# A change to a kernel

A Trainium2 kernel in Tile for eight cores. Each change is traced through the code before it is run; then its result is given, and at the end why.

## The inputs

From the reference program:

~~~python
kernel_name = 'mk_conv_seq_d2_conv_nchw256_cc1be4'
~~~

The reference program's inputs, by name, type and shape, before any split over the cores:

~~~text
x: bfloat16 [32, 256, 32, 32]
L0_conv_Wg: bfloat16 [128, 256]
L0_conv_bg: bfloat16 [128]
L0_conv_Wth: bfloat16 [128, 256]
L0_conv_bth: bfloat16 [128]
L0_conv_Wph: bfloat16 [128, 256]
L0_conv_bph: bfloat16 [128]
L0_conv_Ww: bfloat16 [256, 128]
L0_conv_bw: bfloat16 [256]
L0_conv_gamma: bfloat16 [256]
L0_conv_beta: bfloat16 [256]
L1_conv_weights: bfloat16 [256, 256, 3, 3]
L1_conv_gamma: bfloat16 [256]
L1_conv_beta: bfloat16 [256]
~~~

## The kernel

This version passes the check below.

~~~python
import math
import ml_dtypes
import numpy as np
from concourse import mybir
from concourse.libnrt import (
    PhysicalAddress,
    get_dma_mask_from_physical,
    logical_to_physical_core_id,
)
BF16 = mybir.dt.bfloat16
F16 = mybir.dt.float16
F32 = mybir.dt.float32
AF = mybir.ActivationFunctionType
ALU = mybir.AluOpType
ET = mybir.EngineType
AX = mybir.AxisListType
GROUPS = [list(range(8))]
J = 4
HW = 1024
PW = 34
EPS = 1e-5
G = 4
DIRECT = 2
NPIX = 32 * HW
O_X = 0
O_U = 16384
O_YP = 28672
O_ZZ = 36864
O_REC = 53248
O_P = 36864
O_TH = 69632
O_PH = 73728
O_G = 77824
O_YN = 84064
O_SGN = 90112
O_HS = 99328
O_UP = 108544
O_RAW = 117760
O_A = 127232
O_WY = 136576
O_V = 153664
O_YC = 153664
O_ZERO = 157760
def input_shard_spec():
    return {"x": (("core_a", "core_b", "hbm"), None, None, None)}
def kernel(tc, ins, outs):
    nc = tc.nc
    out = outs[0]
    x_in = ins["x"]
    eye = np.eye(128, dtype=np.float32)
    identb_d = nc.inline_tensor(eye.astype(ml_dtypes.bfloat16), name="c_identb")
    with (
        tc.sbuf_pool(name="misc", bufs=1) as misc,
        tc.sbuf_pool(name="main", bufs=1) as main,
    ):
        xt = [main.tile([128, 2, HW], BF16, name=f"x{j}", offset=O_X + j * 4096) for j in range(J)]
        wsm = misc.tile([128, 3, 256], BF16, name="wsm")
        ww = misc.tile([128, 2, 128], BF16, name="ww")
        identb = misc.tile([128, 128], BF16, name="identb")
        identh = misc.tile([128, 128], F16, name="identh")
        vecb = misc.tile([128, 16], BF16, name="vecb")
        vec = misc.tile([128, 16], F32, name="vec")
        raw = [main.tile([128, 2304], BF16, name=f"raw{h}", offset=O_RAW + h * 4608) for h in range(2)]
        def xview(j):
            return x_in[j].rearrange("(k p) h w -> p k (h w)", p=128)
        nc.scalar.dma_start(out=identb[:], in_=identb_d[:, :])
        for i, n in enumerate(("L0_conv_Wth", "L0_conv_Wph", "L0_conv_Wg")):
            nc.scalar.dma_start(out=wsm[:, i, :], in_=ins[n][:, :])
        for k in range(2):
            nc.sync.dma_start(out=xt[0][:, k, :], in_=xview(0)[:, k, :])
        with nc.allow_non_contiguous_dma("small vectors"):
            for c, n in ((0, "L0_conv_bth"), (1, "L0_conv_bph"), (2, "L0_conv_bg")):
                nc.gpsimd.dma_start(out=vecb[:, c : c + 1], in_=ins[n].rearrange("(p o) -> p o", o=1))
        nc.scalar.dma_start(out=ww[:], in_=ins["L0_conv_Ww"].rearrange("(k p) c -> p k c", p=128))
        nc.sync.dma_start(out=xt[1][:], in_=xview(1))
        wv = ins["L1_conv_weights"].rearrange("(k p) i a b -> k p (i a b)", p=128)
        for h in range(2):
            nc.sync.dma_start(out=raw[h][:], in_=wv[h])
        nc.sync.dma_start(out=xt[2][:], in_=xview(2))
        nc.sync.dma_start(out=xt[3][:], in_=xview(3))
        with nc.allow_non_contiguous_dma("small vectors"):
            for c, n in ((4, "L0_conv_gamma"), (6, "L0_conv_beta")):
                nc.sync.dma_start(out=vecb[:, c : c + 2], in_=ins[n].rearrange("(k p) -> p k", p=128))
            for c, n in ((8, "L1_conv_gamma"), (12, "L1_conv_beta")):
                for half in range(2):
                    nc.sync.dma_start(
                        out=vecb[half * 64 : half * 64 + 64, c : c + 4], in_=ins[n].rearrange("(g p) -> p g", p=64)
                    )
        nc.vector.tensor_copy(vec[:, 0:3], vecb[:, 0:3])
        nc.vector.tensor_copy(identh[:], identb[:])
        mhalf = misc.tile([128, 2], F32, name="mhalf")
        nc.gpsimd.memset(mhalf[:], -0.5)
        st1 = misc.tile([128, 2, 8, 6], F32, name="st1")
        mv1 = misc.tile([128, 2, 2], F32, name="mv1")
        rcv1 = misc.tile([128, 8, 4], F32, name="rcv1")
        gl1 = misc.tile([128, 2, 2], F32, name="gl1")
        s1 = misc.tile([128, 2], F32, name="s1")
        t1 = misc.tile([128, 2], F32, name="t1")
        tmp1 = misc.tile([128, 2], F32, name="tmp1")
        nm1 = misc.tile([128, 2], F32, name="nm1")
        asum = misc.tile([128, 2], F32, name="asum")
        asg = misc.tile([128, 4], F32, name="asg")
        en = misc.tile([128, 4], F32, name="en")
        acc = misc.tile([128, G, 12], F32, name="acc")
        nc.gpsimd.memset(acc[:], 0.0)
        rsall = misc.tile([128, J, 8, 1], F32, name="rsall")
        inr = misc.tile([128, 2], F32, name="inr")
        inrb = misc.tile([128, 2], BF16, name="inrb")
        ones = misc.tile([128, 1], BF16, name="ones")
        flag = misc.tile([1, 1], mybir.dt.int32, name="flag")
        nc.gpsimd.memset(ones[:], 1.0)
        W1 = misc.tile([128, 2, 3, 64], BF16, name="W1")
        wT = misc.tile([128, 6, 128], BF16, name="wT")
        wwT = misc.tile([128, 2, 128], BF16, name="wwT")
        wy = [main.tile([128, 2, HW], F16, name=f"wy{j}", offset=O_WY + j * 4096) for j in range(J)]
        U = main.tile([128, 2, 12, 256], BF16, name="U", offset=O_U)
        sgn = [main.tile([128, 9, 256], BF16, name=f"sgn{h}", offset=O_SGN + h * 4608) for h in range(2)]
        hs = [main.tile([128, 9, 256], BF16, name=f"hs{h}", offset=O_HS + h * 4608) for h in range(2)]
        up = [main.tile([128, 2, 3, 256], BF16, name=f"up{h}", offset=O_UP + h * 3072) for h in range(2)]
        e02 = main.tile([128, 2, 3, 256], BF16, name="e02", offset=O_UP + 6144)
        def sign_weights(h, part):
            isl = slice(part * 128, part * 128 + 128)
            nc.scalar.activation(
                sgn[h][:, :, isl].rearrange("p t i -> p i t"),
                raw[h][:].rearrange("p (i t) -> p i t", t=9)[:, isl], AF.Sign,
            )
        def abs_weights(h):
            nc.vector.tensor_reduce(asum[:, h : h + 1], raw[h][:], AX.X, ALU.add, apply_absolute_value=True)
        def prep_weights(h):
            nc.gpsimd.tensor_scalar_mul(hs[h][:], sgn[h][:], 0.5)
            nc.gpsimd.tensor_tensor(e02[:, h], hs[h][:, 0:3], hs[h][:, 6:9], ALU.add)
            nc.gpsimd.tensor_tensor(up[h][:, 0], e02[:, h], hs[h][:, 3:6], ALU.add)
            nc.gpsimd.tensor_tensor(up[h][:, 1], e02[:, h], hs[h][:, 3:6], ALU.subtract)
        def utrans(ps_tile, h, k, grp, eng):
            pt = ps_tile(BF16, 1024)
            for e in range(6):
                kk, kx = grp * 2 + e // 3, e % 3
                isl = slice(k * 128, (k + 1) * 128)
                if kk == 0:
                    src = sgn[h][:, kx, isl]
                elif kk == 3:
                    src = sgn[h][:, 6 + kx, isl]
                else:
                    src = up[h][:, kk - 1, kx, isl]
                nc.tensor.transpose(pt[:, e * 128 : (e + 1) * 128], src, identb[:])
            dst = U[:, k, grp * 6 : grp * 6 + 6, h * 128 : (h + 1) * 128]
            srcp = pt[:, :768].rearrange("p (e o) -> p e o", o=128)
            if eng == "v":
                nc.vector.tensor_copy(dst, srcp)
            else:
                nc.scalar.copy(dst, srcp)
        def w1trans(ps_tile):
            pt = ps_tile(BF16, 1024)
            for k in range(2):
                for kx in range(3):
                    e = k * 3 + kx
                    nc.tensor.transpose(
                        pt[:, e * 64 : e * 64 + 64], sgn[0][0:64, 3 + kx, k * 128 : (k + 1) * 128], identb[0:64, 0:64]
                    )
            nc.vector.tensor_copy(W1[:].rearrange("p a b c -> p (a b c)"), pt[:, :384])
        with tc.psum_pool(name="psA", bufs=1) as psA:
            def mm(dtype=F32, n=512):
                return psA.tile([128, n], dtype, name="mm", tag="mm", bufs=4)
            zero = main.tile([128, 512], BF16, name="zero", offset=O_ZERO)
            nc.vector.memset(zero[:], 0.0)
            def warm(n):
                ps = mm()
                for _ in range(n):
                    nc.tensor.matmul(ps[:], zero[:, :128], zero[:], start=True, stop=True)
            th, ph, gT, P, yn = {}, {}, {}, {}, {}
            def wtrans():
                pw = mm(BF16, 1024)
                for i in range(3):
                    for k in range(2):
                        q = i * 2 + k
                        nc.tensor.transpose(
                            pw[:, q * 128 : (q + 1) * 128], wsm[:, i, k * 128 : (k + 1) * 128], identb[:]
                        )
                nc.vector.tensor_copy(wT[:].rearrange("p a b -> p (a b)"), pw[:, :768])
            def wwtrans():
                pw = mm(BF16, 1024)
                for k in range(2):
                    nc.tensor.transpose(pw[:, k * 128 : (k + 1) * 128], ww[:, k, :], identb[:])
                nc.vector.tensor_copy(wwT[:].rearrange("p a b -> p (a b)"), pw[:, :256])
            def project(j, wi, n):
                d = ph if wi else th
                if n == 0:
                    o = (O_PH if wi else O_TH) + j % 2 * 2048
                    d[j] = main.tile([128, HW], F16, name=f"{'ph' if wi else 'th'}{j}", offset=o)
                ps = mm()
                for k in range(2):
                    nc.tensor.matmul(
                        ps[:], wT[:, wi * 2 + k, :], xt[j][:, k, n * 512 : (n + 1) * 512],
                        start=(k == 0), stop=(k == 1),
                    )
                dsl = d[j][:, n * 512 : (n + 1) * 512]
                if wi == 0:
                    nc.scalar.activation(dsl, ps[:], AF.Identity, bias=vec[:, 0:1])
                else:
                    nc.vector.tensor_scalar_add(dsl, ps[:], vec[:, 1:2])
            def project_g(j, q):
                if q == 0:
                    gT[j] = main.tile([128, 8, 129], F16, name=f"g{j}", offset=O_G + j % 3 * 2080)
                    nc.gpsimd.memset(gT[j][:, :, 128:129], 1.0)
                ps = mm()
                for t in range(4):
                    m = q * 4 + t
                    for k in range(2):
                        nc.tensor.matmul(
                            ps[:, t * 128 : (t + 1) * 128], xt[j][:, k, m * 128 : (m + 1) * 128], wT[:, 4 + k, :],
                            start=(k == 0), stop=(k == 1),
                        )
                nc.vector.tensor_copy(
                    gT[j][:, q * 4 : q * 4 + 4, :128], ps[:].rearrange("p (t c) -> p t c", c=128)
                )
            def qkv(j):
                return [
                    lambda: project(j, 1, 0), lambda: project(j, 0, 0), lambda: project(j, 0, 1),
                    lambda: project(j, 1, 1), lambda: project_g(j, 0), lambda: project_g(j, 1),
                ]
            def ftile(j, m):
                if m == 0:
                    P[j] = main.tile([128, 8, HW], F16, name=f"P{j}", offset=O_P + (j % 2) * 16384)
                ps = psA.tile([128, HW], F32, name="f", tag="f", bufs=2)
                for n in range(2):
                    nc.tensor.matmul(
                        ps[:, n * 512 : (n + 1) * 512], ph[j][:, m * 128 : (m + 1) * 128],
                        th[j][:, n * 512 : (n + 1) * 512], start=True, stop=True,
                    )
                nc.scalar.activation(P[j][:, m, :], ps[:], AF.Exp)
            ypsum = {}
            def ytile(j, t):
                if t == 0:
                    yn[j] = main.tile([128, 8, 128], F16, name=f"yn{j}", offset=O_YN + (j % 2) * 2048)
                if t % 2 == 0:
                    ypsum[j] = mm()
                ps = ypsum[j]
                o = (t % 2) * 129
                for m in range(8):
                    nc.tensor.matmul(
                        ps[:, o : o + 129], P[j][:, m, t * 128 : (t + 1) * 128], gT[j][:, m, :],
                        start=(m == 0), stop=(m == 7),
                    )
                if t % 2 == 1:
                    v = ps[:, :258].rearrange("p (t c) -> p t c", c=129)
                    rs = rsall[:, j, t - 1 : t + 1, :]
                    nc.vector.reciprocal(rs, v[:, :, 128:129])
                    nc.vector.tensor_tensor(
                        yn[j][:, t - 1 : t + 1, :], v[:, :, :128], rs.broadcast_to([128, 2, 128]), ALU.mult
                    )
            yc = {}
            def ytrans(j, n):
                pt = mm(F16, 1024)
                for t in range(4):
                    nc.tensor.transpose(pt[:, t * 128 : (t + 1) * 128], yn[j][:, n * 4 + t, :], identh[:])
                yc[j, n] = main.tile([128, 512], F16, name=f"yc{j}{n}", offset=O_YC + (j * 2 + n) % 4 * 1024)
                nc.vector.tensor_scalar_add(yc[j, n][:], pt[:, :512], vec[:, 2:3])
            def wyout(j, n):
                for h in range(2):
                    ps = mm()
                    nc.tensor.matmul(ps[:], wwT[:, h, :], yc[j, n][:], start=True, stop=True)
                    nc.vector.bn_stats(st1[:, h, j * 2 + n, :], ps[:])
                    nc.scalar.copy(wy[j][:, h, n * 512 : (n + 1) * 512], ps[:])
            def in_range():
                r = rsall[:].rearrange("p a b c -> p (a b c)")
                junk = misc.tile([128, J * 8], BF16, name="junk")
                nc.vector.tensor_scalar(
                    junk[:], r, 1.0 / 60000.0, 0.0, ALU.is_ge, ALU.add, accum_out=inr[:, 0:1])
                nc.vector.tensor_scalar(
                    junk[:], r, 1.0 / 64.0, 0.0, ALU.is_le, ALU.add, accum_out=inr[:, 1:2])
                nc.vector.tensor_copy(inrb[:], inr[:])
            def set_flag():
                ps = mm()
                for c in range(2):
                    nc.tensor.matmul(ps[0:1, 0:1], inrb[:, c : c + 1], ones[:], start=(c == 0), stop=(c == 1))
                nc.vector.tensor_scalar(flag[:], ps[0:1, 0:1], float(2 * 128 * J * 8), None, ALU.not_equal)
            def local_stats():
                for h in range(2):
                    nc.vector.bn_aggr(mv1[:, h, :], st1[:, h, :, :].rearrange("p a b -> p (a b)"))
                nc.vector.tensor_tensor(tmp1[:], mv1[:, :, 0], mv1[:, :, 0], ALU.mult)
                nc.vector.tensor_tensor(mv1[:, :, 1], tmp1[:], mv1[:, :, 1], ALU.add)
            def unsafe():
                return nc.values_load(flag[:], min_val=0, max_val=1) != 0
            def safe_attention(j):
                o = 158784
                thf = main.tile([128, HW], F32, name=f"thf{j}", offset=o)
                phf = main.tile([128, HW], F32, name=f"phf{j}", offset=o + 4096)
                Ps = main.tile([128, HW], F16, name=f"Ps{j}", offset=o + 8192)
                PT = main.tile([128, 8, 128], F16, name=f"PT{j}", offset=o + 10240)
                gs = main.tile([128, 8, 128], F16, name=f"gs{j}", offset=o + 12288)
                ys = main.tile([128, 8, 128], F16, name=f"ys{j}", offset=o + 14336)
                ycs = main.tile([128, 512], F16, name=f"ycs{j}", offset=o + 16384)
                mx = misc.tile([128, 3], F32, name="mx", tag="mx", bufs=1)
                for wi, d in ((0, thf), (1, phf)):
                    for n in range(2):
                        nsl = slice(n * 512, (n + 1) * 512)
                        ps = mm()
                        for k in range(2):
                            nc.tensor.matmul(
                                ps[:], wT[:, wi * 2 + k, :], xt[j][:, k, nsl], start=(k == 0), stop=(k == 1)
                            )
                        nc.vector.tensor_scalar_add(d[:, nsl], ps[:], vec[:, wi : wi + 1])
                for q in range(2):
                    ps = mm()
                    for t in range(4):
                        m = q * 4 + t
                        for k in range(2):
                            nc.tensor.matmul(
                                ps[:, t * 128 : (t + 1) * 128], xt[j][:, k, m * 128 : (m + 1) * 128],
                                wT[:, 4 + k, :], start=(k == 0), stop=(k == 1),
                            )
                    nc.vector.tensor_copy(gs[:, q * 4 : q * 4 + 4, :], ps[:].rearrange("p (t c) -> p t c", c=128))
                for t in range(8):
                    ps = psA.tile([128, HW], F32, name="f", tag="f", bufs=2)
                    for n in range(2):
                        nsl = slice(n * 512, (n + 1) * 512)
                        nc.tensor.matmul(
                            ps[:, nsl], thf[:, t * 128 : (t + 1) * 128], phf[:, nsl], start=True, stop=True
                        )
                    nc.vector.tensor_reduce(mx[:, 0:1], ps[:], AX.X, ALU.max)
                    nc.vector.tensor_scalar_mul(mx[:, 0:1], mx[:, 0:1], -1.0)
                    nc.scalar.activation(Ps[:], ps[:], AF.Exp, bias=mx[:, 0:1], accum_out=mx[:, 1:2])
                    pt = mm(F16, 1024)
                    for m in range(8):
                        nc.tensor.transpose(
                            pt[:, m * 128 : (m + 1) * 128], Ps[:, m * 128 : (m + 1) * 128], identh[:]
                        )
                    nc.vector.tensor_copy(PT[:].rearrange("p a b -> p (a b)"), pt[:])
                    py = mm()
                    for m in range(8):
                        nc.tensor.matmul(py[:, :128], PT[:, m, :], gs[:, m, :], start=(m == 0), stop=(m == 7))
                    nc.vector.reciprocal(mx[:, 2:3], mx[:, 1:2])
                    nc.vector.tensor_scalar_mul(ys[:, t, :], py[:, :128], mx[:, 2:3])
                for n in range(2):
                    pt = mm(F16, 1024)
                    for t in range(4):
                        nc.tensor.transpose(pt[:, t * 128 : (t + 1) * 128], ys[:, n * 4 + t, :], identh[:])
                    nc.vector.tensor_scalar_add(ycs[:], pt[:, :512], vec[:, 2:3])
                    for h in range(2):
                        ps = mm()
                        nc.tensor.matmul(ps[:], wwT[:, h, :], ycs[:], start=True, stop=True)
                        nc.vector.bn_stats(st1[:, h, j * 2 + n, :], ps[:])
                        nc.scalar.copy(wy[j][:, h, n * 512 : (n + 1) * 512], ps[:])
            with tc.manual_schedule(engines={ET.PE, ET.Activation, ET.DVE}):
                warm(8)
                wtrans()
                warm(4)
                for piece in qkv(0)[:4]:
                    piece()
                fill = qkv(0)[4:] + [wwtrans] + qkv(1) + [lambda: abs_weights(0), lambda: abs_weights(1)]
                for m in range(8):
                    ftile(0, m)
                    for piece in fill[:2] if m < 4 else fill[:1]:
                        piece()
                    fill = fill[2 if m < 4 else 1 :]
                assert not fill
                for j in range(J):
                    fill = {t: [] for t in range(9)}
                    if j > 0:
                        fill[0].append(lambda: ytrans(j - 1, 1))
                        fill[1].append(lambda: wyout(j - 1, 1))
                    fill[4].append(lambda: ytrans(j, 0))
                    fill[5].append(lambda: wyout(j, 0))
                    if j + 2 < J:
                        for t, piece in enumerate(qkv(j + 2)):
                            fill[t + 2].append(piece)
                    if j < 2:
                        fill[2].append(lambda: sign_weights(j, 0))
                        fill[6].append(lambda: sign_weights(j, 1))
                        fill[7].append(lambda: prep_weights(j))
                    if j == 2:
                        for q in range(4):
                            fill[q + 4].append(lambda q=q: utrans(mm, 0, q // 2, q % 2, "v"))
                        fill[6].append(lambda: w1trans(mm))
                    for t in range(8):
                        if j + 1 < J - 1:
                            ftile(j + 1, t)
                        elif j + 1 < J and t < 4:
                            ftile(j + 1, 2 * t)
                            ftile(j + 1, 2 * t + 1)
                        ytile(j, t)
                        for piece in fill[t]:
                            piece()
                ytrans(J - 1, 1)
                in_range()
                utrans(mm, 1, 0, 0, "s")
                wyout(J - 1, 1)
                set_flag()
                local_stats()
                for q in range(1, 4):
                    utrans(mm, 1, q // 2, q % 2, "s")
                warm(12)
                with tc.If(unsafe(), preferred_fallthrough_block=False):
                    for j in range(J):
                        safe_attention(j)
                    local_stats()
            nc.vector.tensor_copy(vec[:, 4:16], vecb[:, 4:16])
            nc.vector.tensor_scalar_mul(vec[:, 4:6], vec[:, 4:6], math.sqrt(8.0))
            nc.vector.tensor_scalar_mul(vec[:, 8:12], vec[:, 8:12], math.sqrt(NPIX))
            with tc.collective(replica_groups=GROUPS, shared_outs=[rcv1[:]], sems=48) as cc:
                inc = cc.remote_dma_broadcast_einops(
                    rcv1[:], mv1[:].rearrange("p a b -> p (a b)"), remote_sem=cc.sems[0], repeat="R p f -> S p R f"
                )
                cc.wait_inc(cc.sems[0], inc, acquire=[rcv1[:]])
            with nc.allow_non_contiguous_dma("small vectors"):
                for half in range(2):
                    for q in range(2):
                        nc.sync.dma_start(
                            out=asg[half * 64 : half * 64 + 64, q::2], in_=asum[q * 64 : q * 64 + 64, :]
                        )
            nc.gpsimd.tensor_scalar_mul(asg[:], asg[:], 1.0 / (2304.0 * math.sqrt(EPS * NPIX)))
            nc.gpsimd.tensor_tensor(asg[:], asg[:], asg[:], ALU.mult)
            nc.vector.tensor_reduce(
                gl1[:].rearrange("p a b -> p (a b)"), rcv1[:].rearrange("p r f -> p f r"), AX.X, ALU.add
            )
            nc.vector.tensor_scalar_mul(nm1[:], gl1[:, :, 0], -0.125)
            nc.vector.tensor_tensor(tmp1[:], nm1[:], gl1[:, :, 0], ALU.mult)
            nc.vector.tensor_tensor(tmp1[:], tmp1[:], gl1[:, :, 1], ALU.add)
            nc.vector.tensor_scalar(tmp1[:], tmp1[:], 0.0, 8.0 * EPS, ALU.max, ALU.add)
            nc.gpsimd.tensor_tensor(tmp1[:], tmp1[:], mhalf[:], ALU.pow)
            nc.vector.tensor_tensor(s1[:], tmp1[:], vec[:, 4:6], ALU.mult)
            nc.vector.tensor_tensor(t1[:], nm1[:], s1[:], ALU.mult)
            nc.vector.tensor_tensor(t1[:], t1[:], vec[:, 6:8], ALU.add)
        V = {}
        at = {}
        for j in range(J):
            for k in range(2):
                o = (O_A if j < 2 else O_RAW) + (j % 2 * 2 + k) * 2336
                at[j, k] = main.tile([128, PW * PW], BF16, name=f"a{j}{k}", offset=o)
                nc.gpsimd.memset(at[j, k][:], 0.0)
        rec = main.tile([128, 12, 7, 512], BF16, name="rec", offset=O_REC)
        zz = main.tile([128, G, J, 512], BF16, name="zz", offset=O_ZZ)
        with tc.psum_pool(name="psB", bufs=1) as psB:
            def bank():
                return psB.tile([128, 512], F32, name="M", tag="M", bufs=8)
            def aview(j, k):
                return at[j, k][:].rearrange("p (h w) -> p h w", w=PW)
            def residual(j, k):
                vt = misc.tile([128, HW], F16, name="vt", tag="vt", bufs=2)
                nc.vector.tensor_scalar(vt[:], wy[j][:, k, :], s1[:, k : k + 1], t1[:, k : k + 1], ALU.mult, ALU.add)
                z = xt[j][:, k, :]
                nc.vector.tensor_tensor(z, vt[:], z, ALU.add)
                nc.scalar.activation(aview(j, k)[:, 1:33, 1:33], z.rearrange("p (h w) -> p h w", w=32), AF.Sign)
                for half in range(2):
                    for q in range(2):
                        nc.sync.dma_start(
                            out=zz[half * 64 : half * 64 + 64, k * 2 + q, j, :],
                            in_=xt[j][q * 64 : q * 64 + 64, k, half * 512 : half * 512 + 512],
                        )
            def wino_in(j, k):
                if k == 0:
                    V[j] = main.tile([128, 2, 4, 16, PW], BF16, name=f"V{j}", offset=O_V + j * 8704)
                a = aview(j, k)
                d = [a[:, i : i + 31 : 2, :] for i in range(4)]
                nc.vector.tensor_tensor(V[j][:, k, 1], d[1], d[2], ALU.add)
                nc.vector.tensor_tensor(V[j][:, k, 2], d[2], d[1], ALU.subtract)
                nc.vector.tensor_tensor(V[j][:, k, 0], d[0], d[2], ALU.subtract)
                nc.gpsimd.tensor_tensor(V[j][:, k, 3], d[1], d[3], ALU.subtract)
            def ypt(g, j):
                return main.tile([128, 512], F16, name=f"yp{g}{j}", offset=O_YP + (g % 2) * 4096 + j * 1024)
            yp = {}
            def conv_direct(g, j):
                assert g == 0
                ps = bank()
                i = 0
                for k in range(2):
                    a = aview(j, k)
                    for ky in range(3):
                        for kx in range(3):
                            w = W1[:, k, kx, :] if ky == 1 else U[:, k, (9 if ky else 0) + kx, 0:64]
                            for half in range(2):
                                nc.tensor.matmul(
                                    ps[half * 64 : half * 64 + 64, :], w,
                                    a[:, half * 16 + ky : half * 16 + ky + 16, kx : kx + 32],
                                    start=(i == 0), stop=(i == 17), tile_position=(0, 64 * half),
                                )
                            i += 1
                y = yp[g, j] = ypt(g, j)
                nc.scalar.activation(y[:], ps[:], AF.Copy, accum_out=acc[:, g, 2 * j : 2 * j + 1])
                sq = misc.tile([128, 512], F16, name="sq", tag="sq", bufs=1)
                nc.scalar.activation(sq[:], ps[:], AF.Square, accum_out=acc[:, g, 8 + j : 9 + j])
            M, c1 = {}, {}
            def conv_pe(g, j):
                for pair in ((1, 2), (0, 3)):
                    ps = bank()
                    for o, kk in enumerate(pair):
                        M[g, j, kk] = ps[:, o * 256 : o * 256 + 256]
                        i = 0
                        for k in range(2):
                            for kx in range(3):
                                for half in range(2):
                                    nc.tensor.matmul(
                                        ps[half * 64 : half * 64 + 64, o * 256 : o * 256 + 256],
                                        U[:, k, kk * 3 + kx, g * 64 : g * 64 + 64],
                                        V[j][:, k, kk, half * 8 : half * 8 + 8, kx : kx + 32],
                                        start=(i == 0), stop=(i == 5), tile_position=(0, 64 * half),
                                    )
                                i += 1
                    if pair == (1, 2):
                        c1[g, j] = misc.tile([128, 512], F16, name="c1", tag="c1", bufs=3)
                        nc.scalar.copy(c1[g, j][:], ps[:])
            def conv_out(g, j):
                c = c1[g, j]
                ca = misc.tile([128, 512], F16, name="ca", tag="ca", bufs=1)
                y = yp[g, j] = ypt(g, j)
                yv = y[:].rearrange("p (t r w) -> p t r w", r=2, w=32)
                def r8(ap):
                    return ap.rearrange("p (t w) -> p t w", w=32)
                nc.vector.tensor_tensor(ca[:, :256], c[:, :256], c[:, 256:], ALU.add)
                nc.vector.tensor_tensor(ca[:, 256:], c[:, :256], c[:, 256:], ALU.subtract)
                nc.vector.scalar_tensor_tensor(
                    yv[:, :, 0, :], r8(ca[:, :256]), 0.0, r8(M[g, j, 0]), ALU.add, ALU.add,
                    accum_out=acc[:, g, 2 * j : 2 * j + 1],
                )
                nc.vector.scalar_tensor_tensor(
                    yv[:, :, 1, :], r8(ca[:, 256:]), 0.0, r8(M[g, j, 3]), ALU.add, ALU.subtract,
                    accum_out=acc[:, g, 2 * j + 1 : 2 * j + 2],
                )
                sq = misc.tile([128, 512], F16, name="sq", tag="sq", bufs=1)
                nc.scalar.activation(sq[:], y[:], AF.Square, accum_out=acc[:, g, 8 + j : 9 + j])
            phase = tc.manual_schedule(engines={ET.PE, ET.Activation, ET.DVE})
            phase.__enter__()
            for j in range(3):
                residual(j, 0)
                residual(j, 1)
            conv_direct(0, 0)
            nc.vector.reciprocal(en[:], asg[:])
            residual(3, 0)
            residual(3, 1)
            conv_direct(0, 1)
            for j in (2, 3, 0, 1):
                wino_in(j, 0)
                wino_in(j, 1)
            conv_pe(0, 2)
            conv_pe(0, 3)
            conv_out(0, 2)
            conv_out(0, 3)
            for g in range(G):
                rcv2 = misc.tile([128, 2, 8, 12], F32, name=f"rcv2{g}")
                gl2 = misc.tile([128, 2], F32, name=f"gl2{g}")
                tm2 = misc.tile([128, 2], F32, name=f"tm2{g}")
                s2 = misc.tile([128, 1], F32, name=f"s2{g}")
                t2 = misc.tile([128, 1], F32, name=f"t2{g}")
                slots = [(g * 4 + j) % 12 for j in range(J)]
                with tc.collective(
                    replica_groups=GROUPS, shared_outs=[rcv2[:]], sems=1, stream="stats"
                ) as cc:
                    inc = 0
                    for dst in range(2):
                        for src in range(2):
                            inc += cc.remote_dma_broadcast_einops(
                                rcv2[dst * 64 : dst * 64 + 64, src], acc[src * 64 : src * 64 + 64, g, :],
                                remote_sem=cc.sems[0], repeat="R p f -> S p R f",
                            )
                    cc.wait_inc(cc.sems[0], inc, acquire=[rcv2[:]])
                if g + 1 < G:
                    conv_pe(g + 1, 0)
                if 0 < g < G - 1:
                    conv_pe(g + 1, 1)
                    conv_out(g + 1, 0)
                nc.vector.tensor_reduce(
                    gl2[:, 0:1], rcv2[:, :, :, 0:8].rearrange("p a r f -> p (a r) f"), AX.XY, ALU.add
                )
                nc.vector.tensor_reduce(
                    gl2[:, 1:2], rcv2[:, :, :, 8:12].rearrange("p a r f -> p (a r) f"), AX.XY, ALU.add
                )
                nc.vector.tensor_scalar_mul(tm2[:, 0:1], gl2[:, 0:1], -1.0 / NPIX)
                nc.vector.scalar_tensor_tensor(
                    tm2[:, 1:2], tm2[:, 0:1], gl2[:, 0:1], gl2[:, 1:2], ALU.mult, ALU.add
                )
                nc.vector.tensor_scalar(tm2[:, 1:2], tm2[:, 1:2], 0.0, en[:, g : g + 1], ALU.max, ALU.add)
                nc.gpsimd.tensor_tensor(tm2[:, 1:2], tm2[:, 1:2], mhalf[:, 0:1], ALU.pow)
                nc.vector.tensor_tensor(s2[:], tm2[:, 1:2], vec[:, 8 + g : 9 + g], ALU.mult)
                nc.vector.scalar_tensor_tensor(
                    t2[:], tm2[:, 0:1], s2[:], vec[:, 12 + g : 13 + g], ALU.mult, ALU.add
                )
                with tc.collective(
                    replica_groups=GROUPS, shared_outs=[tm2[:]] + [rec[:, s] for s in slots], sems=2 * J + 2, stream="ship", alternate_barrier_sems=True
                ) as cc:
                    for j in range(J):
                        vb = misc.tile([128, 512], BF16, name="vb", tag="vb", bufs=2)
                        if j == 0:
                            nc.vector.tensor_scalar(vb[:], yp[g, j][:], s2[:], t2[:], ALU.mult, ALU.add)
                        else:
                            nc.scalar.activation(vb[:], yp[g, j][:], AF.Identity, bias=t2[:], scale=s2[:])
                        o = zz[:, g, j, :]
                        nc.vector.tensor_tensor(o, vb[:], o, ALU.add)
                    ship(tc, cc, out, zz, rec, slots, g)
                if g + 1 < G:
                    for j in range(g > 0, J):
                        if j + 1 < J:
                            conv_pe(g + 1, j + 1)
                        conv_out(g + 1, j)
            phase.__exit__(None, None, None)
def ship(tc, cc, out, zz, rec, slots, g):
    nc = tc.nc
    csl = slice(g * 64, (g + 1) * 64)
    for arm in tc.SwitchCoreId([ET.Pool, ET.SP], n=128):
        r = arm.logical % 8
        base = arm.logical - r
        phys = [logical_to_physical_core_id(base + q, arm.node_id_4) for q in range(8)]
        masks = [None] + [get_dma_mask_from_physical(phys[q], phys[0]) for q in range(1, 8)]
        bits = [0] + [m.bit_count() for m in masks[1:]]
        near = [q for q in range(1, 8) if bits[q] == 16]
        far = [q for q in range(1, 8) if bits[q] != 16]
        if r == 0:
            cc.wait_entry_barrier(synchronizes=[])
            ov = out.rearrange("(r j) c a b -> j c r (a b)", j=J)
            for jsl in (slice(0, 1), slice(1, 4)) if g == 0 else (slice(0, 4),):
                for half in range(2):
                    nc.sync.dma_start(
                        out=ov[jsl, csl, 0, half * 512 : half * 512 + 512].rearrange("j c n -> c j n"),
                        in_=zz[half * 64 : half * 64 + 64, g, jsl],
                    )
            for j in range(J):
                for q, ranks in enumerate((near, far)):
                    assert ranks == list(range(ranks[0], ranks[-1] + 1))
                    rsl = slice(ranks[0] - 1, ranks[-1])
                    dst = rec[:, slots[j], rsl]
                    cc.wait_inc(cc.sems[2 * j + q], sum(bits[a] for a in ranks), acquire=[dst])
                    for half in range(2):
                        nc.sync.dma_start(
                            out=ov[j, csl, ranks[0] : ranks[-1] + 1, half * 512 : half * 512 + 512],
                            in_=rec[half * 64 : half * 64 + 64, slots[j], rsl],
                        )
        else:
            pa = PhysicalAddress.from_phys(phys[0], node_id=arm.node_id_4)
            for j in range(J):
                cc.remote_dma(
                    rec[:, slots[j], r - 1, :], zz[:, g, j, :],
                    remote_sem=cc.sems[2 * j + (r in far)], pid=pa.pnc, routing_id=pa.rid,
                    dma_engine_mask=masks[r], local_sem=cc.sems[2 * J + (r in far)],
                )
            cc.wait_inc(
                cc.sems[2 * J + (r in far)], J * bits[r], acquire_for_writing=[zz[:, g]],
                block_collective=(g == G - 1),
            )
~~~

## The check

Each version is built for the chip and then run in the instruction-level simulator with its race detector on. The run must end, and the outputs must be finite and agree with the reference within bounds. A version can fail by a data race, a semaphore race, a deadlock, NaN or inf, wrong values, a read of memory that it has not written, or a refusal by the build. The simulator fills memory that was never written with NaN and refuses most reads of bytes that still belong to an earlier tile. Tile gives a tile its slot at its first write; tiles of one tag take their slots in the order in which the code first writes them, while other ready work may be reordered; a deadlock over slots is found when the kernel is built. The race detector takes semaphore waits and drains, with what follows from them, as order. Queue order serves between TensorE's matmuls and transposes, except in the row-tile case below; on another engine it does not order a compute instruction's write after an earlier compute instruction's read, whatever the distance. It also counts as data races, when nothing orders them, two engines on one PSUM bank and 32-partition quadrant, reads included; two matmuls from different row tiles of one tiling mode into one bank and quadrant; and two Pool instructions in which different Q7 cores both read or both write the same 16 partitions, the cores being counted from each operand's start partition. A wait on an engine's compute instruction covers its earlier compute instructions. Most reads of SBUF or PSUM bytes last written under another tensor's name are refused, padding included.

## Change 1, to the kernel above

~~~diff
--- before.py
+++ after.py
@@ -389,11 +389,15 @@
                 local_stats()
                 for q in range(1, 4):
                     utrans(mm, 1, q // 2, q % 2, "s")
-                warm(12)
+                idle = mm()
+                nc.tensor.matmul(idle[:], zero[:, :128], zero[:], start=True, stop=True)
                 with tc.If(unsafe(), preferred_fallthrough_block=False):
                     for j in range(J):
                         safe_attention(j)
                     local_stats()
+                nc.vector.tensor_copy(wwT[0:1, 0, 0:1], wy[J - 1][0:1, 1, HW - 1 : HW])
+                for _ in range(11):
+                    nc.tensor.matmul(idle[:], zero[:, :128], zero[:], start=True, stop=True)
             nc.vector.tensor_copy(vec[:, 4:16], vecb[:, 4:16])
             nc.vector.tensor_scalar_mul(vec[:, 4:6], vec[:, 4:6], math.sqrt(8.0))
             nc.vector.tensor_scalar_mul(vec[:, 8:12], vec[:, 8:12], math.sqrt(NPIX))
~~~

### Trace

1. The diff has two places.
   - Before the `If`: `warm(12)`, which is one `mm()` tile and 12 matmuls, becomes `idle = mm()` and one matmul. It touches tag `mm` (4 slots, one bank each) and `zero`.
   - After the `If`: a VectorE copy of one fp16 element of `wy[3]` into `wwT[0,0,0]`, then 11 matmuls into `idle`.

2. First place, legality. `idle` is `[128, 512]` F32, which is 2048 bytes or one bank. `zero[:, :128]` and `zero[:]` are bf16, K = 128, N = 512. Each matmul has `start=True, stop=True`, as in `warm`, so each overwrites and nothing accumulates. The total is 1 + 11 = 12, as before. Nothing reads `idle`, so no value depends on it.

3. Does holding `idle` across the `If` starve tag `mm`? `idle` has its first write before the `If` and its last after it, so one of four slots is held throughout.
   - The earlier tiles are the `pt` of `utrans(mm, 1, ...)`, emptied by `nc.scalar.copy`; the two `ps` of `wyout(3, 1)`, emptied by `bn_stats` and a copy; and the `ps` of `set_flag`. All their readers precede the `If`, so three slots come free.

4. Demand inside `safe_attention(0)`.
   - Projections: four `ps`, each read by one `tensor_scalar_add`.
   - The `gs` loop: two, each read by one copy.
   - For t = 0: `pt` is copied to `PT`, then `py` is read by `tensor_scalar_mul`. Trips t = 4 and t = 7 are identical.
   - The tail: `pt`, then two `ps` per n.
   - Each tile's readers come before any instruction that waits for a tile further on, so one free slot would serve and there are three. j = 3 repeats this.

5. Would a strict rotation of slots change that? The fourth `mm()` in the `If` would then fall on `idle`'s slot, whose last use follows the `If` on the in-order PE, and that would be a cycle. Tile allocates from a pool of free slots at the first write, so the fourth tile takes whichever of the other three was released. The printed lines hold no longer-lived `mm` tile to confirm it: between the halves of `ypsum[j]` at most two tiles are opened (t = 4 with j = 0: `ytrans`, `project`). The risk remains small but real.

6. Tag `f` has two slots of two banks. With `mm` that makes 4 + 4 = 8 banks, unchanged. `idle` shares its bank with no other live tile, so no engine collides with it.

7. Second place, the copy. Source: `wy[3][0:1, 1, 1023:1024]`, written by `wyout(3, 1)` with h = 1, n = 1 on ScalarE, and again in the `If` if taken. Both are under the name `wy3`, bytes 148864 to 152960, which nothing overlays (`at` ends at 136576, `V` starts at 153664). The shapes are `[1, 1]` on both sides, SBUF to SBUF, fp16 to bf16 on VectorE, and a cast copy is legal there.

8. Does the write to `wwT` corrupt a weight? The readers of `wwT` are `wyout` and `safe_attention`, all earlier in the code. The write must wait for those PE reads. Tile tracks write-after-read per tile, the `If` body included, and emits the semaphore. After `psA` nothing reads `wwT`, so the odd value in element 0 is dead.

9. The 11 late matmuls read `zero`, bytes 157760 to 158784. Does `safe_attention` overwrite it? `thf` starts at 158784, exactly past the end, and `yc` ends at 153664 + 4096 = 157760. `zero` is intact in both branches.

10. `V[0]` covers 153664 to 162368 and does overlay `zero`. Its first write is `wino_in(0, 0)` on VectorE, well after. The release of `zero` depends on all its accessors, now including these matmuls, so `V[0]` waits for PE. PE reaches those matmuls without needing `V`, so no cycle forms.

11. `psB` takes all eight banks. The bank that held `idle` is released after the eleventh matmul. The first `psB` writer is `conv_direct(0, 0)` on PE, and the Trainium skill's PSUM page says matmuls start and complete in program order. ScalarE reads follow that conv's own completion.

12. Other effects: `local_stats`, `mv1` and the collective are untouched. The copy precedes `vec[:, 4:16]` on VectorE and shares no bytes with it.

13. Weighing: no value that reaches `out` changes, and the overlaid bytes are held by tracked releases. The riskiest access is `idle` kept open over the `If`. It is closed by three remaining slots and by tiles such as `nc.vector.tensor_copy(PT[:]...` that are emptied at once. The forecast is a pass, with a slot deadlock as the residual risk.

Verdict before the run: it passes the check (chance of passing: 72 in 100).

### Result

The version deadlocked.

~~~text
concourse.bass_interp.DeadlockException: Deadlock detected!
Tile mm_1047 (needed by I-1038, BassTileConditionalBlock from kernel.py::394) is waiting for a slot of tag 'mm' (without tag= or offset=, a tile's tag is its name) of pool 'psA' (bufs=4); only 1 of that tag's slots is held (by mm_1022), but this control-flow block can't start until as many are free as its body uses.
If the tiles on a line above must be live at the same time, raise bufs= for their tag or give some of them another tag.
Core 0, ins I-2195, InstTensorCopy from kernel.py::398 deadlocked waiting for instruction I-1306, InstMatmult from kernel.py::341 to complete in instruction I-2195
Core 0, ins I-2195, InstTensorCopy from kernel.py::398 deadlocked waiting for instruction I-1594, InstMatmult from kernel.py::341 to complete in instruction I-2195
Core 0, ins I-2195, InstTensorCopy from kernel.py::398 deadlocked waiting for instruction I-2190, InstTensorCopy from kernel.py::343 to complete in instruction I-2195
Core 0, ins I-2195, InstTensorCopy from kernel.py::398 deadlocked waiti
~~~

## Trying a fix

The message says that mm_1047, needed by the conditional block of line 394, waits for a slot of tag 'mm' (bufs=4) in psA. One slot is held, by mm_1022, and the block starts only when as many are free as its body uses. The change writes `idle = mm()` before the `If` and again in the 11 matmuls after it. That leaves three slots free, while safe_attention opens many mm tiles over all four. The block waits for idle's release, and the release waits for matmuls behind the block. Steps 3 to 5 asked for one free slot only. Line 398 waits for lines 341 and 343 inside that block; the printed message is cut. A repair must leave no mm tile live across the `If`. A fifth slot or a new tag has no bank, since 4 + 4 fill eight. A fresh tile for the late matmuls suffices.

~~~diff
--- before.py
+++ after.py
@@ -397,4 +397,5 @@
                     local_stats()
                 nc.vector.tensor_copy(wwT[0:1, 0, 0:1], wy[J - 1][0:1, 1, HW - 1 : HW])
+                idle = mm()
                 for _ in range(11):
                     nc.tensor.matmul(idle[:], zero[:, :128], zero[:], start=True, stop=True)
~~~

The first tile is now released after its one matmul, so all four mm slots can come free for the block, as with `warm(12)`. The late tile takes its slot after the block and ends before psB needs the bank; the total stays eight banks. What remains is what the deadlock hid: the copy into `wwT` after the block's reads, and `zero` held until the late matmuls. Both rest on tracked waits with no cycle in sight, so a pass is likely. Chance of passing: 91 in 100.

The patched version passed the check.

The pass confirms that ending the first `idle` before the `If` cures the fault; the patched version was not run on a chip. The 1 + 11 matmuls and the copy into `wwT` stay, and only the single tile across the block is given up. "A repair must leave no mm tile live across the `If`" is too strong: a body that uses at most three slots of `mm` would also let `idle` span it.

## Why change 1 failed

The deciding rule comes from the message: a conditional block "can't start until as many are free as its body uses". Each `safe_attention(j)` writes 28 `mm()` tiles: 4 projections, 2 for `gs`, 16 as `pt` and `py`, 6 in the tail. Since three free slots did not suffice, the block asks for all four. Before the change, the tile of `warm(12)` had its last use ahead of the `If`.

On a chip. The build stops while the instructions are being ordered, so no program exists and nothing reaches a chip.

The trace in hindsight. Step 4 went wrong: "one free slot would serve and there are three." It assumed that tiles inside the `If` take and return slots one by one. The block's slot needs are met together at its start.

Step 5 raised the right cycle, `idle`'s last use following the `If`, and named the right residual risk. It played the cycle down by saying that the fourth tile takes a released slot, which does not help a block that asks for its slots together. Its count of at most two tiles opened between the halves of `ypsum[j]` is right, but says nothing about a block. Step 13 repeats the error of step 4 when it says that three remaining slots and tiles emptied at once close the risk.

The printed code showed the ingredients: `mm` has `bufs=4`, the body writes many such tiles, and `idle` is written on both sides of the `If`. The rule that the block needs its slots free before it starts is stated only by the message.

Step 3's three free slots was right. The bytes in steps 7, 9 and 10 recount correctly and do not bear on the failure. The patched version keeps the copy of steps 7 and 8 and the late reads of `zero` of steps 9 and 10, and it passed.

To carry over. When a change keeps a tile of a rotating tag live from before a conditional block to after it, check whether the block's own tiles of that tag use more slots than the held tiles leave free: the block asks for all the slots it uses at its start, even if its tiles are short-lived.
